# A change to a kernel

A Trainium2 kernel in raw Bass. Each change is traced through the code before it is run; then its result is given, and at the end why.

## The inputs

The reference program's inputs, by name, type and shape:

~~~text
x: float32 [4, 512, 256]
ctx_768: float32 [4, 1601, 192]
L0_attn_w_r: float32 [256, 256]
L0_attn_w_k: float32 [256, 256]
L0_attn_w_v: float32 [256, 256]
L0_attn_w_g: float32 [256, 256]
L0_attn_w_o: float32 [256, 256]
L0_attn_time_maa_k: float32 [256]
L0_attn_time_maa_v: float32 [256]
L0_attn_time_maa_r: float32 [256]
L0_attn_time_maa_g: float32 [256]
L0_attn_time_decay: float32 [16]
L0_attn_time_faaaa: float32 [16]
L0_attn_ln_g: float32 [256]
L0_attn_ln_b: float32 [256]
L0_xattn_W_d2v: float32 [256, 192]
L0_xattn_b_d2v: float32 [256]
L0_xattn_W_img: float32 [256, 256]
L0_xattn_b_img: float32 [256]
L0_xattn_W_txt: float32 [256, 256]
L0_xattn_b_txt: float32 [256]
L0_xattn_W_att0: float32 [128, 256]
L0_xattn_b_att0: float32 [128]
L0_xattn_W_att1: float32 [128, 256]
L0_xattn_b_att1: float32 [128]
L0_xattn_W_f1: float32 [1024, 512]
L0_xattn_b_f1: float32 [1024]
L0_xattn_W_f2: float32 [256, 1024]
L0_xattn_b_f2: float32 [256]
L0_ffn_Wg: float32 [256, 8]
L0_ffn_gamma: float32 [8, 256]
L0_ffn_beta: float32 [8, 256]
L0_ffn_W1: float32 [8, 256, 1024]
L0_ffn_b1: float32 [8, 1024]
L0_ffn_W2: float32 [8, 1024, 256]
L0_ffn_b2: float32 [8, 256]
L1_attn_W_qkv: float32 [768, 256]
L1_attn_b_qkv: float32 [768]
L1_attn_W_proj: float32 [256, 256]
L1_attn_b_proj: float32 [256]
L1_attn_gamma: float32 [256]
L1_attn_beta: float32 [256]
L1_xattn_Wq: float32 [256, 256]
L1_xattn_bq: float32 [256]
L1_xattn_Wk: float32 [192, 256]
L1_xattn_bk: float32 [256]
L1_xattn_Wv: float32 [192, 256]
L1_xattn_bv: float32 [256]
L1_xattn_Wo: float32 [256, 256]
L1_xattn_bo: float32 [256]
L1_ffn_wqkv: float32 [2, 256, 1536]
L1_ffn_q_scale: float32 [2, 64]
L1_ffn_k_scale: float32 [2, 64]
L1_ffn_wo: float32 [2, 512, 256]
L1_ffn_ln_g: float32 [2, 256]
L1_ffn_ln_b: float32 [2, 256]
L1_ffn_w1: float32 [2, 256, 1364]
L1_ffn_b1: float32 [2, 1364]
L1_ffn_w2: float32 [2, 682, 256]
L1_ffn_b2: float32 [2, 256]
~~~

## The kernel

This version passes the check below. Parts that the changes do not touch are left out, as marked.

~~~python
from collections import namedtuple
from contextlib import ExitStack
import numpy as np
import concourse.bass as bass
from concourse import mybir
F32 = mybir.dt.float32
BF16 = mybir.dt.bfloat16
ALU = mybir.AluOpType
ACT = mybir.ActivationFunctionType
AX = mybir.AxisListType
P = 128
B, T, D = 4, 512, 256
NTOK = B * T
TILES = NTOK // P
# ... lines 15 to 25 left out
HL, NL = 8, 64
# ... lines 27 to 91 left out
    def up(self, by=1):
        self.line[1] += by
        return self.line[0], by
    def __call__(self, n):
        return self.line[0], self.base + n
    def now(self):
        return self.line[0], self.line[1]
class Use:
    def __init__(self, m, bank, signalled=True):
        self.empty = m.emptied[bank], m.uses[bank]
        m.uses[bank] += 1
        m.fills[bank] += signalled
        self.full = m.filled[bank], m.fills[bank]
        self.done = m.emptied[bank], m.uses[bank]
        self.fill = m.filled[bank], 1
        self.free = m.emptied[bank], 1
# ... lines 108 to 124 left out
    def const(self, name, rows=P):
        o, w = CONST_AT[name]
        return self.consts[0:rows, o:o + w]
# ... lines 128 to 134 left out
    steps, done = [], 0
    for n, step in enumerate(main):
        want = len(side) * (n + 1) // len(main)
        steps += [step] + side[done:want]
        done = want
# ... lines 140 to 144 left out
    for step in plan:
        seen[step[0]] = at[step] = seen.get(step[0], 0) + 1
    return at
def norm_dve(m, s, nth, src, dst, tiles, eps_col=0):
# ... lines 149 to 156 left out
    v.reciprocal(m.rstd[:, a:b], m.std[:, a:b]).then_inc(*s.v_step.up())
# ... lines 158 to 174 left out
        ins = pe.transpose(use.ap[:, n * P:(n + 1) * P], src[:, TPB * g + n, h * P:(h + 1) * P], m.const("ident"))
# ... lines 176 to 203 left out
    end = next(k for k, step in enumerate(plan) if step == ("center", 0, 0))
# ... lines 205 to 211 left out
def rwkv(m, early):
    nc = m.nc
    with ExitStack() as ctx:
# ... lines 215 to 247 left out
        for step in plan:
# ... lines 249 to 254 left out
        use = m.banks(steps, (5, 6, 7))
        use.update(m.banks([p + (j,) for p in plan if p[0] == "score" for j in range(4)], (0, 1, 2, 3)))
        use.update(m.banks([p for p in plan if p[0] == "open"], (4,), signalled=False))
# ... lines 258 to 262 left out
        last = [use["channels", B - 1, 0].done, use["channels", B - 1, 1].done, s.headed.now(), s.cx_rounded.now(), s.w_ternary.now(), s.v_step.now()]
        settle(m, last)
TEXT_MAX = 32
def settle(m, last):
    nc = m.nc
    for e in (nc.tensor, nc.vector, nc.scalar, nc.gpsimd, nc.sync):
        for wait in last:
# ... lines 270 to 299 left out
def rwkv_pe(m, s, t, plan, at, use):
# ... lines 301 to 304 left out
    for step in plan:
        kind = step[0]
        if kind in ("receptance", "key", "gate"):
# ... lines 308 to 317 left out
        elif kind == "key_tok":
            b, pair = step[1:]
# ... lines 320 to 329 left out
        elif kind == "value":
            b, pair = step[1:]
# ... lines 332 to 384 left out
        elif kind == "product":
            b, c = step[1:]
            y_bank = use["open", b, c].ap
            for j in range(4):
                pe.wait_ge(*use["score", b, c, j].done)
# ... lines 390 to 422 left out
        elif kind == "project":
            b, pair = step[1:]
# ... lines 425 to 440 left out
        elif kind == "ctx_turn":
            u = use[step]
            pe.wait_ge(*s.peak(1))
            pe.wait_ge(*u.empty)
            pe.transpose(u.ap[0:1, 0:P], t["mcols"][:, 39:40], m.const("ident")).then_inc(*u.fill)
# ... lines 446 to 455 left out
def rwkv_dve(m, s, t, plan, at, use):
# ... lines 457 to 465 left out
    for step in plan:
        kind = step[0]
# ... lines 468 to 496 left out
        elif kind == "receptance":
# ... lines 498 to 501 left out
            v.tensor_tensor(t["r_state"][b % 2][:, c, :].rearrange("p (n t) -> p n t", t=P),
                            t["r_ch"][b % 2][:, c, :].rearrange("p (n t) -> p n t", t=P),
                            t["wquery"][:, c, :].unsqueeze(1).to_broadcast([P, TPB, P]), ALU.mult).then_inc(*s.r_state.up())
        elif kind == "key_tok":
            b, pair = step[1:]
# ... lines 507 to 513 left out
        elif kind == "open":
            b, c = step[1:]
            if c < TPB - 1:
# ... lines 517 to 520 left out
                v.tensor_tensor(outer[:], u.ap[:, 0:D].rearrange("p (h v) -> p h v", v=P),
                                m.const("diag16").unsqueeze(1).to_broadcast([P, 2, P]), ALU.mult).then_inc(*u.free)
# ... lines 523 to 545 left out
        elif kind == "invert":
            b, = step[1:]
            v.wait_ge(*use["variance", b].done)
            v.reciprocal(t["std"][:], t["std"][:]).then_inc(*s.inverted.up())
# ... lines 550 to 560 left out
        elif kind == "project":
            b, pair = step[1:]
# ... lines 563 to 567 left out
        elif kind == "norm":
            b, = step[1:]
            v.wait_ge(*use["project", b, 1].done)
            norm_dve(m, s, b + 1, m.x_tok, m.x_tok, group(b))
        elif kind in EARLY_STEPS:
# ... lines 573 to 585 left out
def early_dve(m, s, t, use, step):
    v, kind = m.nc.vector, step[0]
    if kind in ("abs", "ternary"):
# ... lines 589 to 613 left out
    elif kind == "ctx_col":
        v.wait_ge(*s.cx_read(len(CHUNKS)))
        v.tensor_reduce(t["mcols"][:, 39:40], t["mcols"][:, 0:len(CHUNKS)], AX.X, ALU.max).then_inc(*s.peak.up())
# ... lines 617 to 620 left out
    elif kind == "ctx_wide":
# ... lines 622 to 625 left out
        v.reciprocal(t["inv"][:, 0:1], t["iscale"][:, 0:1]).then_inc(*s.c_scaled.up())
# ... lines 627 to 633 left out
def rwkv_act(m, s, t, plan, at, use):
# ... lines 635 to 637 left out
    for step in plan:
        kind = step[0]
# ... lines 640 to 650 left out
        elif kind in ("receptance", "key", "gate"):
            b, c = step[1:]
            name, u = {"receptance": "r_ch", "key": "k_ch", "gate": "gate"}[kind], use[step]
            if b > 1 and c == 0:
# ... lines 655 to 657 left out
                elif kind == "key":
                    for j in range(4):
                        act.wait_ge(*use["score", b - 2, TPB - 1, j].full)
# ... lines 661 to 669 left out
        elif kind == "value":
            b, pair = step[1:]
# ... lines 672 to 682 left out
        elif kind == "product":
# ... lines 684 to 687 left out
            if b > 1 and c == 0:
                act.wait_ge(*use["project", b - 2, 1].full)
# ... lines 690 to 704 left out
        elif kind == "invert":
# ... lines 706 to 710 left out
            act.copy(t["wide"][:].rearrange("p (a c) -> p a c", c=N0),
                     t["std"][:].unsqueeze(2).to_broadcast([P, TPB * H0, N0])).then_inc(*s.widened.up())
# ... lines 713 to 730 left out
def rwkv_pool(m, s, t, plan, at, use):
# ... lines 732 to 734 left out
    for step in plan:
        kind = step[0]
# ... lines 737 to 745 left out
        elif kind == "heads":
# ... lines 747 to 750 left out
            if n > 3:
                ob, oc = divmod((n - 4) // 2, TPB)
                for j in range(4):
                    g.wait_ge(*use["score", ob, oc, j].full)
            g.tensor_tensor(t["r_heads"][n % 4][:], t["r_ch"][b % 2][:, h, c * P:(c + 1) * P].unsqueeze(1).to_broadcast([P, 2, P]),
                            t["head2"][:].unsqueeze(2).to_broadcast([P, 2, P]), ALU.mult).then_inc(*s.headed.up())
# ... lines 757 to 783 left out
    for step in first[1:5]:
# ... lines 785 to 846 left out
        use = m.banks(steps, (4, 5, 6, 7))
# ... lines 848 to 930 left out
    for step in plan:
# ... lines 932 to 951 left out
def peak_pe(m, s, t, use, nth, slot):
    pe = m.nc.tensor
    u = use["peak", slot]
    pe.wait_ge(*s.peak(nth))
    pe.wait_ge(*u.empty)
    pe.matmul(u.ap[:, 0:P], t["mcols"][:, 39:40].to_broadcast([P, P]), m.const("ident"), start=True, stop=True).then_inc(*u.fill)
def peak_dve(m, s, t, use, slot, first, end):
# ... lines 959 to 961 left out
    v.tensor_reduce(t["mcols"][:, 39:40], t["mcols"][:, first:end], AX.X, ALU.max).then_inc(*s.peak.up())
# ... lines 963 to 968 left out
    v.reciprocal(t["inv"][:, sl], t["iscale"][:, sl]).then_inc(*s.scaled.up())
# ... lines 970 to 984 left out
        ins = v.tensor_scalar(t["wscale"][:, j], u.ap[:, j], 1.0 / (p * c * w), 1e-5, ALU.mult, ALU.max)
# ... lines 986 to 1120 left out
def bitnet_attention_pe(m, s, t, use, plan):
    pe = m.nc.tensor
    for step in plan:
        kind = step[0]
# ... lines 1125 to 1159 left out
        elif kind == "turn":
            i, g = step[1:]
            u = use[step]
            pe.wait_ge(*use["score", i, g // 2].done)
# ... lines 1164 to 1169 left out
        elif kind == "product":
# ... lines 1171 to 1175 left out
            for kt in range(KT):
                if kt % 4 == 0:
                    pe.wait_ge(*use["turn", i, kt // 4].done)
# ... lines 1179 to 1182 left out
        elif kind == "later":
# ... lines 1184 to 1187 left out
            pe.transpose(u.ap[:, 0:P], t["o_tok"][i % 2][:], m.const("ident")).then_inc(*u.fill)
# ... lines 1189 to 1193 left out
def bitnet_attention_dve(m, s, t, use, plan):
    v = m.nc.vector
    fused = t["fused"]
    v.reciprocal(t["unscale"][:], t["s_out"][:, 2:4]).then_inc(*s.v_step.up())
# ... lines 1198 to 1206 left out
    for step in plan:
        kind = step[0]
        if kind in ("asked", "keys", "values"):
# ... lines 1210 to 1260 left out
        elif kind == "product":
# ... lines 1262 to 1264 left out
            v.wait_ge(*use["score", i, 1].done)
            v.tensor_tensor(r, t["sums"][:, i, 0:1], t["sums"][:, i, 1:2], ALU.add).then_inc(*s.v_step.up())
            v.wait_ge(*s.v_step.now())
            v.reciprocal(r, r).then_inc(*s.v_step.up())
# ... lines 1269 to 1290 left out
def bitnet_attention_act(m, s, t, use, plan):
    act = m.nc.scalar
    act.wait_ge(*s.k_biased(2))
    for step in plan:
        kind = step[0]
        if step[:2] == ("low", "asked"):
            r, = step[2:]
            layer, b = divmod(r, B)
            if layer:
                act.wait_ge(*use["score", TPB * b + TPB - 1, 1].full)
# ... lines 1301 to 1303 left out
        elif kind == "keys":
# ... lines 1305 to 1307 left out
            if layer and c % 4 == 0:
                act.wait_ge(*use["score", TPB * b + TPB - 1, 1].full)
            act.wait_ge(*u.full)
            act.activation(t["keys"][:, b, 0, a:e], u.ap[:, 0:e - a], ACT.Identity, bias=t["key_bias"][:, layer:layer + 1]).then_inc(*s.k_high.up())
        elif kind == "exp":
            i, = step[1:]
            act.wait_ge(*s.shifted(i + 1))
            if i > 1:
                act.wait_ge(*use["turn", i - 2, 3].full)
# ... lines 1317 to 1336 left out
    done = 64
# ... lines 1338 to 1387 left out
def bitnet_ffn_dve(m, s, t, use):
# ... lines 1389 to 1402 left out
    v.scalar_tensor_tensor(t["hbias"][:], u.ap[:, 0:8 * B].rearrange("p (f b) -> p f b", b=B), t["s_out"][:, 5:6],
                           m.cols[:, o:o + 8].unsqueeze(2).to_broadcast([P, 8, B]), ALU.mult, ALU.add).then_inc(*u.free)
# ... lines 1405 to 1466 left out
EARLY = 8
# ... lines 1468 to 1485 left out
def experts(m, gate, split):
    nc = m.nc
    with ExitStack() as ctx:
# ... lines 1489 to 1528 left out
        use = m.banks(steps, tuple(range(8)))
# ... lines 1530 to 1532 left out
        turn = experts_pe(m, s, moved, t, use, plan)
# ... lines 1534 to 1545 left out
def experts_sp(m, s, moved, t, use, plan, split):
# ... lines 1547 to 1559 left out
    for e in range(3, NE):
        weights(e)
        if e == 3:
            sp.dma_start(t["b2"], dram["moe_b2"].unsqueeze(0).to_broadcast([P, NE, D])).then_inc(*s.b_loaded.up(16))
# ... lines 1564 to 1570 left out
def experts_pe(m, s, moved, t, use, plan):
# ... lines 1572 to 1574 left out
    before, every = t["seen"][0][:, EARLY - 1:EARLY + TILES - 1, :], t["seen"][0][:, EARLY + TILES - 1, :]
# ... lines 1576 to 1590 left out
        ins = pe.matmul(u.ap[:, 0:groups * HALF_TILES], t["low_hot"][:, i, :], t["hot"][:, i, 0:groups, :].rearrange("p x c -> p (x c)"),
                        start=n == 0, stop=n == 2 * TILES - 1)
# ... lines 1593 to 1595 left out
    for step in plan:
        kind, j = step[:2]
# ... lines 1598 to 1636 left out
    def turn(g):
# ... lines 1638 to 1641 left out
def experts_dve(m, s, moved, t, use, plan):
# ... lines 1643 to 1661 left out
    v.tensor_tensor(line(cmp2), line(cmp2), m.const("lower").unsqueeze(1).to_broadcast([P, TILES, 64]), ALU.mult).then_inc(*s.v_step.up())
# ... lines 1663 to 1670 left out
    now = [a[:, EARLY:, :] for a in seen]
    v.tensor_scalar(now[0], gate, 1.5, None, ALU.is_lt).then_inc(*s.v_step.up())
    for n, back in enumerate((1, 2, 4, 8)):
# ... lines 1674 to 1680 left out
    v.reciprocal(m.rstd[:, 0:TILES], m.std[:, 0:TILES]).then_inc(*s.v_step.up())
# ... lines 1682 to 1703 left out
    v.tensor_tensor(spread, chosen, place.unsqueeze(1).to_broadcast(pairs), ALU.mult).then_inc(*s.v_step.up())
# ... lines 1705 to 1711 left out
    for _, i in PAIRS_BACK:
        v.tensor_tensor(t["hot"][:, i, 2, :], m.const("ramp")[:, 0:HALF_TILES].unsqueeze(1).to_broadcast([P, TILES, HALF_TILES]),
                        high[:, i].unsqueeze(2).to_broadcast([P, TILES, HALF_TILES]), ALU.is_equal).then_inc(*s.hot_made.up())
# ... lines 1715 to 1723 left out
    owner, got, row = t["owner"], t["got"], t["row"]
# ... lines 1725 to 1756 left out
    v.reciprocal(top[:], gsum[:]).then_inc(*s.v_step.up())
# ... lines 1758 to 1761 left out
    v.tensor_tensor(spread, chosen, gate.unsqueeze(1).to_broadcast(pairs), ALU.mult).then_inc(*s.v_step.up())
    v.wait_ge(*s.v_step.now())
    v.tensor_reduce(t["weight"][:], spread, AX.X, ALU.add).then_inc(*s.v_step.up())
    v.tensor_scalar(gsum[:], gsum[:], 1.0, None, ALU.add).then_inc(*s.weighed.up())
# ... lines 1766 to 1768 left out
    for step in plan:
        kind, j = step[:2]
# ... lines 1771 to 1794 left out
        elif kind == "second":
# ... lines 1796 to 1801 left out
            v.tensor_tensor(t["y_out"][j % 2], u.ap.rearrange("p (a d) -> p a d", d=D),
                            t["b2"][:, bass.ds(owner[j], 1), :].to_broadcast([P, 2, D]), ALU.add).then_inc(*u.free)
# ... lines 1804 to 1809 left out
                ins = v.scalar_tensor_tensor(x, t["back"][:, k, tile, :], t["weight"][:, k, tile:tile + 1], x, ALU.mult, ALU.add)
# ... lines 1811 to 1824 left out
def combined_dve(m, s, t, g):
    v, q = m.nc.vector, slice(TPB * g, TPB * g + TPB)
    v.wait_ge(*s.deviation(g + 2))
    v.reciprocal(m.rstd[:, q], m.std[:, q]).then_inc(*s.v_step.up())
    v.wait_ge(*s.v_step.now())
    v.scalar_tensor_tensor(t["minus"][:, q], m.mv[:, q, 0], -1.0, m.rstd[:, q], ALU.mult, ALU.mult).then_inc(*s.centred.up())
def experts_act(m, s, t, use, plan):
# ... lines 1832 to 1848 left out
    for step in plan:
        kind, j = step[:2]
# ... lines 1851 to 1867 left out
        elif kind == "residual":
            if j == 0:
                act.wait_ge(*s.weighed(1))
# ... lines 1871 to 1883 left out
def experts_pool(m, s, moved, t, use):
# ... lines 1885 to 1891 left out
    g.tensor_tensor(t["blank"], t["blank"], m.const("left").to_broadcast([P, HALF_TILES]), ALU.subtract).then_inc(*s.prepared.up())
    def gather(j):
        if j > 1:
            g.wait_ge(*use["turn", j - 2].full)
# ... lines 1896 to 1928 left out
def linear_plan():
    inputs = lambda b: [[("q", b, c) for c in range(HALVES)] + [("kv", b, n) for n in range(TPB)]]
    read = lambda b: [[("state", b)], [("read", b, n) for n in range(TPB)]]
    project = lambda b: [[("project", b, n) for n in range(TPB)] + [("spread", b), ("root", b), ("scale", b)]]
# ... lines 1933 to 1977 left out
        for step in plan:
# ... lines 1979 to 1982 left out
        use = m.banks(steps, (4, 5, 6, 7))
        use.update(m.banks([p for p in plan if p[0] in ("keys", "value", "queries")], (0, 2)))
# ... lines 1985 to 1991 left out
def linear_sp(m, s, t, use, plan, weights_free, over):
# ... lines 1993 to 2005 left out
    for step in plan:
        kind, b = step[0], step[-1]
# ... lines 2008 to 2011 left out
        elif kind == "regroup":
            oc = t["o_ch"]
# ... lines 2014 to 2019 left out
            if b > 1:
                sp.wait_ge(*use["project", b - 2, TPB - 1].full)
# ... lines 2022 to 2049 left out
    for n, step in enumerate(plan):
        kind, b = step[:2] if len(step) > 1 else (step[0], None)
# ... lines 2052 to 2054 left out
        if kind in PREPARED:
# ... lines 2056 to 2112 left out
def linear_dve(m, s, t, use, plan, nth):
# ... lines 2114 to 2116 left out
    for step in plan:
        kind, b = step[:2] if len(step) > 1 else (step[0], None)
        if kind in PREPARED:
# ... lines 2120 to 2150 left out
        elif kind == "read":
# ... lines 2152 to 2159 left out
            v.reciprocal(den[:], den[:]).then_inc(*s.v_step.up())
# ... lines 2161 to 2170 left out
        elif kind == "spread":
            for n in range(TPB):
                v.wait_ge(*use["project", b, n].done)
# ... lines 2174 to 2191 left out
        ins = v.bn_stats(m.stats[:, i, :], tiles[n])
# ... lines 2193 to 2195 left out
        ins = v.bn_aggr(m.mv[:, i, :], m.stats[:, i, :])
    ins.then_inc(*s.variance.up())
def linear_scale(m, s, tiles, b, nth):
    v = m.nc.vector
    v.wait_ge(*s.deviation(nth))
    v.reciprocal(m.rstd[:, TPB * b:TPB * (b + 1)], m.std[:, TPB * b:TPB * (b + 1)]).then_inc(*s.v_step.up())
    v.wait_ge(*s.v_step.now())
    for n, i in enumerate(group(b)):
        ins = v.tensor_scalar(tiles[n], tiles[n], m.mv[:, i, 0:1], m.rstd[:, i:i + 1], ALU.subtract, ALU.mult)
    ins.then_inc(*s.normed.up())
def linear_act(m, s, t, use, plan, nth):
    act = m.nc.scalar
    act.wait_ge(*s.ones(2))
    for step in plan:
        kind, b = step[:2] if len(step) > 1 else (step[0], None)
        if kind in PREPARED:
# ... lines 2212 to 2229 left out
        elif kind == "regroup":
            oc = t["o_ch"]
            if b:
                act.wait_ge(*s.rg_stored(16 * H0 * b))
            for h in range(HALVES):
                u = use["regroup", b, h]
                act.wait_ge(*u.full)
                act.copy(oc[:, h, :].rearrange("p (s m) -> p s m", s=N0), u.ap.rearrange("p (m s) -> p s m", s=N0)).then_inc(*u.free)
        elif kind in ("root", "root_last"):
# ... lines 2239 to 2247 left out
    for step in plan:
        kind, b = step[:2] if len(step) > 1 else (step[0], None)
# ... lines 2250 to 2267 left out
    pe, kind = m.nc.tensor, step[0]
# ... lines 2269 to 2304 left out
    v, kind = m.nc.vector, step[0]
# ... lines 2306 to 2335 left out
    act, kind = m.nc.scalar, step[0]
# ... lines 2337 to 2370 left out
def split_pool(m, s, t, use, b, first=0):
# ... lines 2372 to 2391 left out
EXPS = 8
# ... lines 2393 to 2429 left out
        end = KT * u + KT - 1 + BEHIND
# ... lines 2431 to 2434 left out
    done = 0
# ... lines 2436 to 2449 left out
        done = max(done, upto)
# ... lines 2451 to 2477 left out
        wide, use = [], {}
# ... lines 2479 to 2501 left out
def late_source(dram, piece):
    name, layer, h, a, b = piece
    rows, blocks = piece_rows(piece)
# ... lines 2505 to 2507 left out
def late_view(a, piece):
    rows, blocks = piece_rows(piece)
    width = piece[4] - piece[3]
    return a[0:rows, 0:blocks * width].rearrange("p (c o) -> p c o", o=width)
def late_sp(m, late, t, n):
    sp, dram, pieces = m.nc.sync, m.dram, late_pieces()
    if n:
        piece = pieces[n - 1]
        name, layer, h, a, b = piece
        rows, blocks = piece_rows(piece)
# ... lines 2518 to 2524 left out
def cross_sp(m, s, late, t, use, plan, outer):
    sp, dram = m.nc.sync, m.dram
    def load(u):
# ... lines 2528 to 2530 left out
        if u > 2:
            sp.wait_ge(*use["pair", KT * (u - 2) - 1].full)
# ... lines 2533 to 2540 left out
    for step in plan:
        kind = step[0]
# ... lines 2543 to 2565 left out
def cross_pe(m, s, t, use, plan):
    pe = m.nc.tensor
    for step in plan:
        kind = step[0]
        if kind in PREPARED:
# ... lines 2571 to 2605 left out
        elif kind == "product":
# ... lines 2607 to 2609 left out
            total, rows, exps = use["sum", n], keys_of(kt), t["exps"][k % EXPS]
            if (n, kt) == (UPB * AHEAD, 0):
                pe.wait_ge(*use["value", b, KT - 1].done)
            pe.wait_ge(*use["pair", k].done)
            if kt == 0:
                pe.wait_ge(*total.empty)
# ... lines 2616 to 2655 left out
def cross_dve(m, s, t, use, plan):
    v = m.nc.vector
    v.tensor_copy(t["ident_b"][:], m.const("ident")).then_inc(*s.v_step.up())
    for step in plan:
        kind = step[0]
        if kind in PREPARED:
# ... lines 2662 to 2667 left out
        elif kind == "cut":
            n, = step[1:]
            peak, parts = t["peak"][n % 2], t["parts"][n % 2]
# ... lines 2671 to 2673 left out
            v.tensor_tensor(peak[:], t["maxes"][n % 2][:, :, 0], t["maxes"][n % 2][:, :, 1], ALU.max).then_inc(*s.v_step.up())
# ... lines 2675 to 2685 left out
        elif kind == "gather":
            n, = step[1:]
            b, first = divmod(HU * n, HX)
            total, rs = use["sum", n], t["rsum"][n % 2]
# ... lines 2690 to 2693 left out
            v.reciprocal(rs[:], total.ap[:, ASKED:T]).then_inc(*s.v_step.up())
# ... lines 2695 to 2699 left out
            ins.then_inc(*total.free)
# ... lines 2701 to 2718 left out
        elif kind == "scale":
# ... lines 2720 to 2722 left out
            v.reciprocal(m.rstd[:, tiles], m.std[:, tiles]).then_inc(*s.v_step.up())
# ... lines 2724 to 2730 left out
    for step in plan:
        kind = step[0]
        if kind in PREPARED:
# ... lines 2734 to 2767 left out
def cross_pool(m, s, late, t, use, plan):
    g = m.nc.gpsimd
    for step in plan:
        kind = step[0]
# ... lines 2772 to 2783 left out
        elif kind == "pair":
            k, = step[1:]
            n, kt = divmod(k, KT)
            if k % (UPB * KT) == KT:
# ... lines 2788 to 2790 left out
                g.tensor_tensor(x, x, m.row("xa_bo").unsqueeze(1).to_broadcast([P, TPB, D]), ALU.add).then_inc(*s.biased.up())
            if kt in ADDED[1:]:
                total, exps = t["added"][n % 2], t["exps"][k % EXPS]
                g.wait_ge(*use[step].done)
                if kt == ADDED[1]:
                    if n > 1:
                        g.wait_ge(*s.multiplied(KT * (n - 1)))
                    g.wait_ge(*use["pair", k + ADDED[0] - kt].done)
                    other = t["exps"][(k + ADDED[0] - kt) % EXPS]
                else:
                    g.wait_ge(*s.added.now())
                    other = total
                g.tensor_tensor(total, other, exps, ALU.add).then_inc(*s.added.up())
WU, UNITS_W = 2, TILES // 2
LAG = 3
HALF = NL // 2
FULL = (HT - 1) * P
def windowed_plan():
    def project(u):
        steps = [("project", u, w, which) for w in range(WU) for which in range(3)]
        following = [("split", u + 1)] if 1 < u + 1 < UNITS_W else []
        return steps[:4] + following + steps[4:] + [("invert", u)]
    def rotate(u):
        order = [(u, w, which) for w in range(WU) for which in range(2)]
        steps = []
        for n, o in enumerate(order):
            steps += [("rotate",) + o] if u or n > 1 else []
            steps.append(("scale",) + o)
            if n >= LAG:
                steps.append(("turn",) + order[n - LAG])
        return steps + [("turn",) + o for o in order[-LAG:]]
    start = project(0)
    plan = [("split", 0), ("split", 1)] + start[:4] + [("rotate", 0, 0, 0)] + start[4:5] + [("rotate", 0, 0, 1)] + start[5:]
    plan += mingle(rotate(0), project(1))
    tail, last = [], []
    for u in range(UNITS_W):
        main = []
        for w in range(WU):
            n, before, after = WU * u + w, [], []
            if n == LAST_W - 2:
# ... lines 2831 to 2838 stand in the diff
    return plan + last + tail
def alone(u, w):
    return int((u * WU + w) % TPB == 0)
def flips(u, w):
    blocks = [(x, kk) for x in range(HL) for kk in range(alone(u, w), 2)]
    return [blocks[g:g + 4] for g in range(0, len(blocks), 4)]
def windowed(m, room, outer):
    nc = m.nc
    wqkv = room[:, 0:2 * HALVES * 3 * INNER].rearrange("p (x h o) -> p x h o", x=2, h=HALVES)
# ... lines 2848 to 2871 left out
        elif p[0] in ("transpose", "first", "channels"):
            found += [p + (i,) for i in range(2)]
    return found
def windowed_attention(m, layer, f, fs, f_use, outer):
    nc = m.nc
    with ExitStack() as ctx:
        sb = lambda name, shape, dt=F32: ctx.enter_context(nc.sbuf_tensor(name + "_l%d" % layer, list(shape), dt))
        ring = lambda name, n, shape, dt=F32: [sb("%s%d" % (name, i), shape, dt) for i in range(n)]
        t = dict(w1=f["w1"], w2=f["w2"], wqkv=f["wqkv"], wo=sb("wo", [P, 4, D]),
                 shifted=sb("x_shifted", [P, WU * P]), x=[a.rearrange("p (x h c) -> p x h c", x=2, h=HALVES) for a in (f["x"][:, 0:2 * BANK], f["x"][:, 2 * BANK:4 * BANK])],
                 tab=sb("rotary", [P, TPB, 4, NL]), mask=sb("mask", [P, 2 * P]), mask_b=sb("mask_b", [P, 2 * P], BF16),
                 ident_b=sb("ident_b", [P, P], BF16), sq=f["squares"],
                 raw=[f["raw"][:].rearrange("p (w a c) -> p w a c", w=WU, a=2), sb("qk_raw1", [P, WU, 2, INNER])[:]],
                 norm=ring("qk_norm", 3, [P, WU, 2 * HL]), turned=ring("qk_rot", LAG + 2, [P, INNER]),
                 other=ring("qk_other", 2, [P, INNER]), q=ring("w_q", 2, [P, 4, WU * P]), k=ring("w_k", 3, [P, 4, WU * P]),
                 v=ring("w_v", 5, [P, WU, INNER]), p=ring("w_p", 2, [P, HL, 2 * P]), pt=ring("w_pt", 2, [P, HL, 2, P]),
                 peak=ring("w_max", 2, [P, HL]), total=ring("w_sum", 2, [P, HL]), oc=ring("w_oc", 2, [P, 4, P]))
        s = m.signals("tables_loaded wo_loaded tables shifted in_high in_low squared summed rooted v_step "
                      "inverted swapped swung added rotated peaks weighed")
# ... lines 2891 to 2897 stand in the diff
            elif p[0] == "flip":
                steps += [p + (g,) for g in range(len(flips(*p[1:])))]
            elif p[0] == "score":
                for x in range(2):
                    use[p + (x,)] = Use(m, 2 * x)
        use.update(m.banks(steps, (4, 5, 6, 7)))
        f["attended"] = use["output", UNITS_W - 1, WU - 1].done
        f_use.update({step: use[step] for step in ffn_uses(GATED_FIRST)})
# ... lines 2906 to 2929 left out
def attention_pe(m, s, t, use, plan, layer, outer, fs, f):
    pe = m.nc.tensor
    for step in plan:
        kind, u = step[:2]
        if step in GATED_FIRST:
            if kind == "normalise":
                pe.wait_ge(*use["output", 2 * u + 1, WU - 1].done)
            ffn_pe(m, fs, f, use, [step], layer, outer)
        elif kind == "project":
# ... lines 2939 to 2951 left out
        elif kind == "turn":
# ... lines 2953 to 2956 left out
            for c in range(4):
                ins = pe.transpose(b.ap[:, c * P:(c + 1) * P], t["turned"][n % (LAG + 2)][:, c * P:(c + 1) * P], m.const("ident"))
            ins.then_inc(*b.fill)
        elif kind == "score":
            w, = step[2:]
            lo = alone(u, w) * P
            pe.wait_ge(*s.tables(8))
            for which in range(2):
                pe.wait_ge(*use["turn", u, w, which].done)
            for x in range(2):
                pe.wait_ge(*use[step + (x,)].empty)
                for bank in (2 * x, 2 * x + 1):
                    out = m.psum[:, bank, :].rearrange("p (x j) -> p x j", x=2)[:, :, lo:2 * P]
                    pe.matmul(out, t["ident_b"][:], t["mask_b"][:, lo:2 * P].unsqueeze(1).to_broadcast([P, 2, 2 * P - lo]),
                              start=True, stop=False, skip_group_check=True)
            for p in range(4):
                for keys, c0, c1 in window_keys(t, u, w):
                    for x in range(2):
                        lane = slice(x * NL, (x + 1) * NL)
                        out = m.psum[:, 2 * x + p // 2, (p % 2) * 2 * P + c0:(p % 2) * 2 * P + c1]
                        ins = pe.matmul(out, t["q"][u % 2][lane, p, w * P:(w + 1) * P], keys[lane, p, :],
                                        start=False, stop=True, skip_group_check=True)
                        if (p, c1) == (3, 2 * P):
                            ins.then_inc(*use[step + (x,)].fill)
        elif kind == "flip":
            w, = step[2:]
# ... lines 2983 to 2993 stand in the diff
            for g in range(len(flips(u, w))):
                pe.wait_ge(*use["flip", u, w, g].done)
            pe.wait_ge(*use["project", u, w, 2].done)
            pe.wait_ge(*b.empty)
            for p in range(4):
                for kk in range(a, 2):
                    at = w - 1 + kk
                    v = t["v"][u % 5][:, at] if at >= 0 else t["v"][(u - 1) % 5][:, WU - 1]
                    for x in range(2):
                        hd = 2 * p + x
                        ins = pe.matmul(b.ap[NL * x:NL * (x + 1), p * P:(p + 1) * P], v[:, hd * NL:(hd + 1) * NL],
                                        t["pt"][n % 2][:, 4 * x + p, kk, :], start=kk == a, stop=kk == 1)
            ins.then_inc(*b.fill)
        elif kind == "output":
            w, = step[2:]
            n, b = WU * u + w, use[step]
            pe.wait_ge(*use["combine", u, w].done)
            pe.wait_ge(*s.wo_loaded(16))
            pe.wait_ge(*b.empty)
            for c in range(4):
                ins = pe.matmul(b.ap[:, 0:D], t["oc"][n % 2][:, c, :], t["wo"][:, c, :], start=c == 0, stop=c == 3)
            ins.then_inc(*b.fill)
def tables_dve(m, s, t, layer):
# ... lines 3017 to 3020 left out
    v.tensor_copy(t["ident_b"][:], m.const("ident")).then_inc(*s.tables.up())
    for n, name in ((0, "q_scale"), (2, "k_scale")):
        scale = m.row(name, layer * NL, (layer + 1) * NL)
        wide = lambda a, w: a.unsqueeze(1).to_broadcast([P, TPB, w])
        v.tensor_tensor(tab[:, :, n, :], tab[:, :, n, :], wide(scale, NL), ALU.mult).then_inc(*s.tables.up())
        for a, b in ((0, HALF), (HALF, NL)):
            crossed = scale[:, HALF:NL] if a == 0 else scale[:, 0:HALF]
            v.tensor_tensor(tab[:, :, n + 1, a:b], tab[:, :, n + 1, a:b], wide(crossed, HALF), ALU.mult).then_inc(*s.tables.up())
def attention_dve(m, s, t, use, plan, layer, outer, fs, f):
    v = m.nc.vector
    heads3 = lambda a: a.rearrange("p (h c) -> p h c", c=NL)
    tab = t["tab"]
    for step in plan:
        kind, u = step[:2]
        if step in GATED_FIRST:
# ... lines 3036 to 3045 left out
        elif kind == "project":
# ... lines 3047 to 3052 left out
        elif kind == "invert":
# ... lines 3054 to 3057 left out
            v.reciprocal(norm[:], norm[:]).then_inc(*s.inverted.up())
        elif kind == "rotate":
# ... lines 3060 to 3062 left out
            cos = tab[:, (u * WU + w) % TPB, 2 * which, :].unsqueeze(1).to_broadcast([P, HL, NL])
            if n > LAG + 1:
                k = n - LAG - 2
                v.wait_ge(*use["turn", k // 4, k % 4 // 2, k % 2].full)
# ... lines 3067 to 3071 left out
            v.tensor_tensor(tn[:], tn[:], t["other"][n % 2][:], ALU.add).then_inc(*s.added.up())
        elif kind == "scale":
            w, which = step[2:]
            n = 4 * u + 2 * w + which
            tn = t["turned"][n % (LAG + 2)]
            norm = t["norm"][u % 3][:, w, which * HL:(which + 1) * HL].unsqueeze(2).to_broadcast([P, HL, NL])
            v.wait_ge(*s.added(n + 1))
            v.wait_ge(*s.inverted(u + 1))
            v.tensor_tensor(heads3(tn[:]), heads3(tn[:]), norm, ALU.mult).then_inc(*s.rotated.up())
# ... lines 3081 to 3087 stand in the diff
                if n > 1:
                    v.wait_ge(*use["score", (n - 2) // WU, (n - 2) % WU, x].done)
                v.wait_ge(*use["score", u, w, x].full)
                v.tensor_reduce(peak[:, h], scores[:, h], AX.X, ALU.max).then_inc(*s.v_step.up())
                v.wait_ge(*s.v_step.now())
# ... lines 3093 to 3106 stand in the diff
        elif kind == "output":
            w, = step[2:]
            b, tile = use[step], u * WU + w
            if layer == 0:
                v.wait_ge(*outer.kept(16))
            v.wait_ge(*b.full)
            v.tensor_tensor(m.x_tok[:, tile, :], b.ap[:, 0:D], m.x_tok[:, tile, :], ALU.add).then_inc(*b.free)
def flip_out(m, t, use, u, w, turn):
    n, a = WU * u + w, alone(u, w)
    engine = (m.nc.scalar, m.nc.vector)[turn]
    copy = (m.nc.scalar.copy, m.nc.vector.tensor_copy)[turn]
    if n > 1:
        engine.wait_ge(*use["combine", (n - 2) // WU, (n - 2) % WU].full)
    for g, blocks in enumerate(flips(u, w)):
        if g % 2 == turn:
            b, x0, count = use["flip", u, w, g], blocks[0][0], 4 // (2 - a)
            engine.wait_ge(*b.full)
            copy(t["pt"][n % 2][:, x0:x0 + count, a:2, :], b.ap.rearrange("p (x c q) -> p x c q", x=count, q=P)).then_inc(*b.free)
def attention_act(m, s, t, use, plan, layer, outer, fs, f):
    act = m.nc.scalar
    for step in plan:
        kind, u = step[:2]
        if step in GATED_FIRST:
# ... lines 3130 to 3132 left out
        elif kind == "split":
            c0 = u * WU * P
            if u > 1:
                act.wait_ge(*use["project", u - 2, WU - 1, 2].full)
# ... lines 3137 to 3139 left out
        elif kind == "project":
# ... lines 3141 to 3145 left out
            if (w, which) == (0, 2) and u > 4:
                act.wait_ge(*use["combine", u - 4, 0].full)
            act.wait_ge(*b.full)
            act.copy(t["v"][u % 5][:, w, :] if which == 2 else raw[:, w, which, :], b.ap).then_inc(*b.free)
            if which == 1:
                for k in range(2):
                    act.wait_ge(*use["project", u, w, k].done)
# ... lines 3153 to 3160 left out
        elif kind == "turn":
            w, which = step[2:]
            b, cols = use[step], slice(w * P, (w + 1) * P)
            view = b.ap.rearrange("p (c t) -> p c t", t=P)
            if which:
                if w == 0 and u > 2:
                    act.wait_ge(*use["score", u - 2, 0, 1].full)
                act.wait_ge(*b.full)
                act.copy(t["k"][u % 3][:, :, cols], view).then_inc(*b.free)
            else:
                if w == 0 and u > 1:
                    act.wait_ge(*use["score", u - 2, WU - 1, 1].full)
                act.wait_ge(*b.full)
                act.copy(t["q"][u % 2][:, :, cols], view).then_inc(*b.free)
        elif kind == "softmax":
            w, = step[2:]
            n, lo = WU * u + w, alone(u, w) * P
# ... lines 3178 to 3184 stand in the diff
                for i in range(4 * x, 4 * x + 4):
                    ins = act.activation(t["p"][n % 2][:, i, lo:2 * P], scores[:, i, :], ACT.Exp, bias=t["peak"][n % 2][:, i:i + 1],
                                         scale=8.0, accum_out=t["total"][n % 2][:, i:i + 1])
                ins.then_inc(*use["score", u, w, x].free)
            if n == LAST_W:
                next_function(m, ACT.Gelu)
# ... lines 3191 to 3197 stand in the diff
                act.wait_ge(*use["output", (n - 2) // WU, (n - 2) % WU].full)
            act.wait_ge(*b.full)
            act.copy(t["oc"][n % 2][:].rearrange("p c t -> p (c t)"), b.ap).then_inc(*b.free)
def attention_pool(m, s, t, use, plan):
    g = m.nc.gpsimd
    heads3 = lambda a: a.rearrange("p (h c) -> p h c", c=NL)
    for step in plan:
        kind, u = step[:2]
        if kind == "split":
            c0, x = u * WU * P, t["x"][u % 2]
            if u > 1:
                g.wait_ge(*use["project", u - 2, WU - 1, 2].full)
# ... lines 3210 to 3212 left out
        elif kind == "rotate":
# ... lines 3214 to 3217 left out
            wide = lambda a: a.unsqueeze(1).to_broadcast([P, HL, HALF])
# ... lines 3219 to 3222 left out
            g.tensor_tensor(o[:, :, 0:HALF], x[:, :, HALF:NL], wide(sin[:, 0:HALF]), ALU.mult)
            g.tensor_tensor(o[:, :, HALF:NL], x[:, :, 0:HALF], wide(sin[:, HALF:NL]), ALU.mult).then_inc(*s.swapped.up())
# ... lines 3225 to 3250 left out
        ffn_pool(m, s, t, use, [step for step in GATED_FIRST if step[0] == "normalise"] + plan, layer)
# ... lines 3252 to 3267 left out
def ffn_pe(m, s, t, use, plan, layer, outer):
    pe = m.nc.tensor
    for step in plan:
        kind, g = step[:2]
# ... lines 3272 to 3301 left out
        elif kind == "second":
            pair, = step[2:]
# ... lines 3304 to 3315 left out
        elif kind == "channels":
            for pair in range(2):
                pe.wait_ge(*use["second", g, pair].done)
            for h in range(HALVES):
                turn_pe(m, use[step + (h,)], m.x_tok, g, h)
def ffn_dve(m, s, t, use, plan, layer):
    v = m.nc.vector
    for step in plan:
        kind, g = step[:2]
# ... lines 3325 to 3335 left out
        elif kind == "deviate":
            h_tok, tiles = t["h_tok"][g % 2], slice(TPB * g, TPB * (g + 1))
            v.wait_ge(*s.late_deviation(g + 1))
            v.reciprocal(m.rstd[:, tiles], m.std[:, tiles]).then_inc(*s.v_step.up())
# ... lines 3340 to 3364 left out
        elif kind == "second":
            pair, = step[2:]
# ... lines 3367 to 3371 left out
        elif kind == "norm":
            for pair in range(2):
                v.wait_ge(*use["second", g, pair].done)
# ... lines 3375 to 3379 left out
    for step in plan:
        kind, g = step[:2]
# ... lines 3382 to 3419 left out
    for step in plan:
        kind, g = step[:2]
# ... lines 3422 to 3439 left out
def build(nc, dram):
# ... lines 3441 to 3450 left out
    with ExitStack() as ctx:
# ... lines 3452 to 3455 left out
        m.consts, m.cols, m.rows = sb("const", [P, NCONST]), sb("cols", [P, NCOL]), sb("rows", [P, NROW])
# ... lines 3457 to 3468 left out
        weights_free, turn, channels = experts(m, gate, split)
# ... lines 3470 to 3532 left out
~~~

## The check

Each version is built for the chip and then run in the instruction-level simulator with its race detector on. The run must end, and the outputs must be finite and agree with the reference within bounds. A version can fail by a data race, a semaphore race, a deadlock, NaN or inf, wrong values, a read of memory that it has not written, or a refusal by the build. The simulator fills memory that was never written with NaN and refuses most reads of bytes that still belong to an earlier tile.

## Change 1, to the kernel above

~~~diff
--- before.py
+++ after.py
@@ -2831,8 +2831,8 @@
                 before, after = GATED_FIRST[0:1], GATED_FIRST[1:2]
             elif n == LAST_W:
                 before = GATED_FIRST[2:3]
-            main += [("score", u, w)] + tail[0:1] + before + [("softmax", u, w)] + after + tail[1:2] + last
-            last, tail = tail[2:], [("flip", u, w), ("combine", u, w), ("output", u, w)]
+            main += [("score", u, w)] + tail[0:2] + before + [("softmax", u, w)] + after + tail[2:3] + last
+            last, tail = tail[3:], [("flip", u, w), ("norms", u, w), ("combine", u, w), ("output", u, w)]
         rotations = rotate(u + 1) if u + 1 < UNITS_W else []
         projections = project(u + 2) if u + 2 < UNITS_W else []
         plan += mingle(main, mingle(rotations, projections))
@@ -2891,7 +2891,7 @@
         plan = windowed_plan()
         steps, use = [], {}
         for p in plan:
-            if p[0] in ("project", "turn", "combine", "output"):
+            if p[0] in ("project", "turn", "norms", "combine", "output"):
                 steps.append(p)
             elif p in GATED_FIRST:
                 steps += ffn_uses([p])
@@ -2983,11 +2983,20 @@
             n = WU * u + w
             for g, blocks in enumerate(flips(u, w)):
                 b = use[step + (g,)]
-                pe.wait_ge(*s.weighed(2 * n + blocks[0][0] // 4 + 1))
+                pe.wait_ge(*use["score", u, w, blocks[0][0] // 4].done)
                 pe.wait_ge(*b.empty)
                 for i, (x, kk) in enumerate(blocks):
                     ins = pe.transpose(b.ap[:, i * P:(i + 1) * P], t["p"][n % 2][:, x, kk * P:(kk + 1) * P], m.const("ident"))
                 ins.then_inc(*b.fill)
+        elif kind == "norms":
+            w, = step[2:]
+            n, b = WU * u + w, use[step]
+            pe.wait_ge(*s.weighed(n + 1))
+            pe.wait_ge(*b.empty)
+            for p in range(4):
+                pair = t["total"][n % 2][:, p:HL:4].unsqueeze(2).to_broadcast([P, 2, NL])
+                ins = pe.matmul(b.ap[:, p * P:(p + 1) * P], pair, m.const("ident"), start=True, stop=True)
+            ins.then_inc(*b.fill)
         elif kind == "combine":
             w, = step[2:]
             n, a, b = WU * u + w, alone(u, w), use[step]
@@ -3081,7 +3090,7 @@
         elif kind == "softmax":
             w, = step[2:]
             n, lo = WU * u + w, alone(u, w) * P
-            peak, total, p = t["peak"][n % 2], t["total"][n % 2], t["p"][n % 2]
+            peak = t["peak"][n % 2]
             scores = m.psum[:, 0:4, :].rearrange("p b (x j) -> p (b x) j", x=2)[:, :, lo:2 * P]
             for x in range(2):
                 h = slice(4 * x, 4 * x + 4)
@@ -3093,14 +3102,19 @@
                 v.tensor_scalar(peak[:, h], peak[:, h], -8.0, None, ALU.mult).then_inc(*s.peaks.up())
             if n >= LAST_W - 2:
                 ffn_dve(m, fs, f, use, GATED_FIRST[n - LAST_W + 2:n - LAST_W + 3], layer)
+        elif kind == "norms":
+            w, = step[2:]
+            total = t["total"][(WU * u + w) % 2]
             for x in range(2):
-                h = slice(4 * x, 4 * x + 4)
                 v.wait_ge(*use["score", u, w, x].done)
-                v.reciprocal(total[:, h], total[:, h]).then_inc(*s.v_step.up())
-                v.wait_ge(*s.v_step.now())
-                for i in range(4 * x, 4 * x + 4):
-                    ins = v.tensor_scalar(p[:, i, lo:2 * P], p[:, i, lo:2 * P], total[:, i:i + 1], None, ALU.mult)
-                ins.then_inc(*s.weighed.up())
+            v.reciprocal(total[:], total[:]).then_inc(*s.weighed.up())
+        elif kind == "combine":
+            w, = step[2:]
+            n, b = WU * u + w, use[step]
+            oc = t["oc"][n % 2][:].rearrange("p c t -> p (c t)")
+            v.wait_ge(*use["norms", u, w].done)
+            v.wait_ge(*b.full)
+            v.tensor_tensor(oc, b.ap, oc, ALU.mult).then_inc(*b.free)
         elif kind == "flip":
             w, = step[2:]
             flip_out(m, t, use, u, w, 1)
@@ -3178,7 +3192,7 @@
             scores = m.psum[:, 0:4, :].rearrange("p b (x j) -> p (b x) j", x=2)[:, :, lo:2 * P]
             if n > 1:
                 before = (n - 2) // WU, (n - 2) % WU
-                act.wait_ge(*s.weighed(2 * (n - 1)))
+                act.wait_ge(*use[("norms",) + before].full)
                 act.wait_ge(*use[("flip",) + before + (len(flips(*before)) - 1,)].full)
             for x in range(2):
                 act.wait_ge(*s.peaks(2 * n + x + 1))
@@ -3191,7 +3205,7 @@
         elif kind == "flip":
             w, = step[2:]
             flip_out(m, t, use, u, w, 0)
-        elif kind == "combine":
+        elif kind == "norms":
             w, = step[2:]
             n, b = WU * u + w, use[step]
             if n > 1:
~~~

### Trace

1. The diff, in order.
   - Plan: the tail becomes `flip, norms, combine, output`. `tail[0:2]` goes ahead of softmax, `tail[2:3]` after it, and `tail[3:]` becomes `last`.
   - Uses: "norms" gets banks from 4 to 7.
   - PE flip waits on `score.done` instead of `weighed`.
   - New PE "norms": four matmuls of the broadcast `total` against ident.
   - DVE softmax loses the reciprocal and the scaling of `p`.
   - New DVE "norms": reciprocal of `total`, incrementing `weighed` once.
   - New DVE "combine": `oc = b.ap * oc`.
   - ACT softmax waits on `norms(n-2).full` instead of `weighed`.
   - The ACT branch that copied combine to `oc` now serves "norms".

2. Plan trips, n = 2u + w.
   - n=0: tail and last are empty, giving score 0, softmax 0.
   - n=1: score 1, flip 0, norms 0, softmax 1, combine 0.
   - n=2: score 2, flip 1, norms 1, softmax 2, combine 1, output 0.
   - n=15: score 15, flip 14, norms 14, a gated step, softmax 15, combine 14, output 13.
   - After the loop `plan + last + tail` adds output 14, then flip, norms, combine and output 15.

   Every window gets each step once. `steps.append(p)` makes the key `("norms", u, w)`, which is what `use[("norms",) + before]` looks up.

3. Does the algebra land on the right heads? Combine puts slot `4 * x + p` at partitions `NL * x` onward, columns `p * P` onward. In norms, `t["total"][n % 2][:, p:HL:4]` gives slots p and p+4, each widened to 64. For p=3 these are columns 3 and 7. Column 64x+c of the stationary operand is thus slot 4x+p. The Trainium skill's TensorE page gives `lhsT.T @ rhs`, so with the identity, output row 64x+c, column q holds the reciprocal sum of query q for slot 4x+p. This matches combine element by element. Scaling the product afterwards equals scaling the probabilities, because the factor depends on query and head only.

4. Are the norms operands legal? The stationary operand is SBUF F32 `[128, 2, 64]`, with free steps 4 and 0, 128 columns in all. Ident is F32 `[128, 128]`. Each output is 128 columns, and four of them fill exactly one 2 KiB bank. `peak_pe` has a broadcast stationary operand, but a two-dimensional one; whether the builder has its own objection to three dimensions is not visible. The SBUF page allows later dims as element steps along the partition, so the hardware form is legal. Each matmul has `start=True`. A later one clears the bank's bits but not its data, and nothing accumulates across the four disjoint ranges.

5. DVE combine: `v.tensor_tensor(oc, b.ap, oc, ALU.mult)` has one PSUM input and one SBUF input, both 128 by 512 F32. The PSUM page's limit of one PSUM tensor input per VectorE instruction is kept. Source and destination `oc` coincide exactly, and a two-source op has no two-port mode.

6. Who orders `total`?
   - ACT's `accum_out` fills columns 4x to 4x+3, then increments `use["score", u, w, x].free`.
   - DVE norms waits on both `score.done` values, then inverts all eight columns and increments `weighed`.
   - PE waits for `weighed(n + 1)`: 1 at n=0, 16 at n=15. One increment per window agrees with that; the old two per window are gone along with both printed consumers of them.
   - ACT softmax n overwrites `total[n % 2]` only after `norms(n-2).full`, which follows PE's read and hence DVE's write.

   For n=2 that is norms 0, already in the plan. The chain is closed on both sides.

7. Who orders `p`? DVE no longer touches it. ACT writes half x, and PE flip waits on `use["score", u, w, blocks[0][0] // 4].done`. With two blocks per head, groups start at heads 0, 2, 4, 6, so the halves are 0, 0, 1, 1. With `alone` they start at 0 and 4, halves 0 and 1. No group crosses a half. ACT's rewrite two windows later still waits on the last flip group's `.full`; the TensorE page states that MATMULs complete in program order, so the last group covers the earlier ones. For an alone window flip reads only kk=1, the part written from `lo=128`. No unwritten column is read.

8. Who orders `oc`? For n>1 the ACT norms branch keeps its wait on `output(n-2).full`, so PE has finished reading that slot. ACT then waits on its own `b.full` and copies the whole 512 columns, incrementing norms' `free`. DVE combine waits on `use["norms", u, w].done` before reading `oc`, and on combine's `b.full` before reading PSUM. Its `b.free` is combine's `.done`, on which PE output waits. All bytes of `oc` are written before they are read.

9. Is a bank freed exactly once? Norms: PE fill, ACT free. Combine: PE fill, DVE free, with the old ACT free moved away to norms. Other readers of combine (`flip_out`, ACT project for `v`) use `.full`, the PE increment, which is unchanged. Since combine's `.done` means DVE is through, a later occupant of the bank cannot collide with the multiply. No printed wait is met by a stray increment.

10. Can the engines lock? Within norms the chain is DVE reciprocal, PE matmul, ACT copy. DVE needs softmax n done by ACT, which is earlier in the plan. ACT's `output(n-2)` wait is on a step emitted in iteration n, ahead of norms n in iteration n+1. PE output n-2 needs DVE combine n-2 from iteration n-1. All waits point backwards in the plan.

11. The gated steps are the exception: DVE runs `GATED_FIRST[n - LAST_W + 2]` inside softmax, so the second one runs a window after its plan place. Could the new DVE combine 12 block before DVE reaches that work? (Take `LAST_W` as 15, the last window.) The order is gated 1, combine 12, output 11, score 14, flip 13, norms 13, softmax 14. Combine 12 on DVE needs PE past gated 1. But DVE's output 11 already needed the same in the old order, as did DVE's half of flip 13. No new kind of dependency arises.

12. Norms 13 on PE may wait for a bank, but DVE norms needs nothing from PE beyond the finished score, and PE score 14 precedes norms 13. If banks rotate, four uses back is flip 13 group 0, freed by ACT's flip before ACT norms. For the alone window 12 it is combine 11, freed by DVE earlier. The allocator's body is left out, so this rests on its rotation.

13. Values: the peak bias is the row maximum times -8 with `scale=8.0`, so the largest exponential is about 1 and each sum is at least about 1. The reciprocal is finite, and unscaled `p` stays in a small range in F32.

14. Weighing: no fault found. The riskiest new access is ACT's refill of `total` two windows on while PE may still be reading it; `act.wait_ge(*use[("norms",) + before].full)` closes it. What remains open is the three-dimensional stationary operand in the builder and the left-out gated and closing lines. The forecast is a pass.

Verdict before the run: it passes the check (chance of passing: 88 in 100).

### Result

The version was refused by the build.

~~~text
AssertionError: matmul: the stationary operand (lhsT) lowers to [[8, 128], [4, 2], [0, 64]], which must be a [K, M] pattern with exactly one free dimension (got 3 dims including the partition dim); slice or rearrange lhsT so its free dims merge (the compiler back end: "RHS AP can only have one free dimension")
  line 3494, in build: windowed(m, room, outer)
  line 2862, in windowed: windowed_attention(m, layer, t, s, use, outer)
  line 2907, in windowed_attention: attention_pe(m, s, t, use, plan, layer, outer, fs, f)
  line 2998, in attention_pe: ins = pe.matmul(b.ap[:, p * P:(p + 1) * P], pair, m.const("ident"), start=True, stop=True)
~~~

## Trying a fix

The build refuses the stationary operand of the new PE "norms" matmul. `t["total"][n % 2][:, p:HL:4].unsqueeze(2).to_broadcast([P, 2, NL])` lowers to a partition dimension `[8, 128]` and two free dimensions, `[4, 2]` and `[0, 64]`. A step of 4 over two slots and a step of 0 over 64 copies cannot merge, while the builder wants exactly one free dimension. Steps 4 and 14 left this open. The `pair` line set it off. A repair must supply the same 64 copies of each slot through one free dimension. One matmul per p and x does so: slot `4 * x + p` broadcast to `[P, NL]`, written to partitions `NL * x` onward. "combine" already splits its output so, and `peak_pe` already broadcasts one column. A widened SBUF tile would need space and synchronisation.

~~~diff
--- before.py
+++ after.py
@@ -2995,6 +2995,8 @@
             pe.wait_ge(*b.empty)
             for p in range(4):
-                pair = t["total"][n % 2][:, p:HL:4].unsqueeze(2).to_broadcast([P, 2, NL])
-                ins = pe.matmul(b.ap[:, p * P:(p + 1) * P], pair, m.const("ident"), start=True, stop=True)
+                for x in range(2):
+                    hd = 4 * x + p
+                    ins = pe.matmul(b.ap[NL * x:NL * (x + 1), p * P:(p + 1) * P], t["total"][n % 2][:, hd:hd + 1].to_broadcast([P, NL]),
+                                    m.const("ident"), start=True, stop=True)
             ins.then_inc(*b.fill)
         elif kind == "combine":
~~~

Each stationary operand now has the single free pattern `[0, 64]`. The eight outputs are disjoint and cover the whole bank, each opening and closing its own group, so no partial sum is lost. The single fill still follows the last matmul, and semaphore counts and space are unchanged. The remaining risk is a fault that the refusal hid, chiefly bank rotation around the gated steps or a left-out closing line. A pass is the likelier outcome. Chance of passing: 86 in 100.

The patched version passed the check.

The run confirms that the build accepts the one-column broadcast and that the whole change then agrees with the reference, without a race or a deadlock; the patched version was not run on a chip. The patch cures the fault for the check. It adds no wait and gives up no part of the change, only the pairing of two slots in one matmul: eight matmuls replace four. No other printed line needs the same mending.

## Why change 1 failed

Two free dimensions, each with a count above 1, fold into one only if the outer step equals the inner step times the inner count. Here that product is 0 × 64 = 0 and the outer step is 4. The build states the limit to one free dimension in its message, and quotes the compiler back end for it. Before the change the sums reached no matmul: DVE scaled `p` by `total[:, i:i + 1]`, one slot at a time.

On a chip. The build refuses this version, so no program exists and nothing reaches a chip.

The trace in hindsight. Step 4 is where the fault slipped through. It wrote the operand's pattern out correctly, with "free steps 4 and 0", noted that `peak_pe` broadcasts only in two dimensions, and then rested the legality of the form on the SBUF page's statement that later dims are element steps along the partition. That statement says what a later dim means in an operand in general; how many free dims the build accepts in a stationary operand is a separate rule, so the legality that step 4 concluded does not follow.

The printed code gave hints. `peak_pe` uses `t["mcols"][:, 39:40].to_broadcast([P, P])`, and other printed stationary operands, such as `t["low_hot"][:, i, :]` and `t["q"][u % 2][lane, p, w * P:(w + 1) * P]`, each leave one free dim. In the mask matmul the several free axes stand in the moving operand and the output.

Step 14 kept the operand as an open point but ranked it below the reuse of `total`. Step 11 took `LAST_W` as 15 without its definition. The algebra of step 3 holds, and the patched version keeps it.

To carry over. When a change gives a matmul without a DoubleRow `perf_mode` a new stationary operand, write its pattern as step and count pairs and merge what merges: more than one free dimension left over, as with a slice of several columns broadcast along a new inner axis, is refused by the build.
